# A change to a kernel

A Trainium2 kernel in raw Bass. Each change is traced through the code before it is run; then its result is given, and at the end why.

## The inputs

The reference program's inputs, by name, type and shape:

~~~text
x: float32 [6250, 256]
src: int32 [106250]
dst: int32 [106250]
edge_attr_128: float32 [106250, 128]
edge_weight1: float32 [106250, 1]
node_vec1: float32 [6250, 1]
node_vec1_n2: float32 [6250, 1]
L0_gnn_W1: float32 [256, 512]
L0_gnn_b1: float32 [512]
L0_gnn_g1: float32 [512]
L0_gnn_bt1: float32 [512]
L0_gnn_W2: float32 [512, 256]
L0_gnn_b2: float32 [256]
L0_gnn_g2: float32 [256]
L0_gnn_bt2: float32 [256]
L0_gnn_eps_gin: float32 []
L1_gnn_Wq: float32 [256, 256]
L1_gnn_bq: float32 [256]
L1_gnn_Wk: float32 [256, 256]
L1_gnn_bk: float32 [256]
L1_gnn_Wv: float32 [256, 256]
L1_gnn_bv: float32 [256]
L1_gnn_Wo: float32 [256, 256]
L1_gnn_bo: float32 [256]
L2_gnn_z_in: float32 [512, 256]
L2_gnn_z_out: float32 [512, 256]
L2_gnn_W_cent: float32 [1, 256]
L2_gnn_b_cent: float32 [256]
L2_gnn_W_vor: float32 [1, 256]
L2_gnn_b_vor: float32 [256]
L2_gnn_W_sum: float32 [128, 256]
L2_gnn_b_sum: float32 [256]
L3_gnn_W_in: float32 [256, 256]
L3_gnn_b_in: float32 [256]
L3_gnn_W_out: float32 [256, 256]
L3_gnn_b_out: float32 [256]
L3_gnn_W_ih: float32 [768, 512]
L3_gnn_b_ih: float32 [768]
L3_gnn_W_hh: float32 [768, 256]
L3_gnn_b_hh: float32 [768]
~~~

## The kernel

This version passes the check below. Parts that the changes do not touch are left out, as marked.

~~~python
import numpy as np
import concourse.bass as bass
from concourse import mybir
from contextlib import ExitStack
F32 = mybir.dt.float32
BF16 = mybir.dt.bfloat16
I32 = mybir.dt.int32
ALU = mybir.AluOpType
ACT = mybir.ActivationFunctionType
AX = mybir.AxisListType
P = 128
N, D, E, EA = 6250, 256, 106250, 128
# ... lines 13 to 16 left out
NW = -(-N // P)
NPAD = NW * P
TAIL = N - (NW - 1) * P
NC = -(-E // P) + 1
U = 16
IT = -(-(NC - 1 + NW - 1) // U)
STEPS = IT * U
# ... lines 24 to 28 left out
GROUPS = P // HEADS
# ... lines 30 to 46 left out
class Kit:
    pass
def sbuf(nc, ctx, name, shape, dt=F32):
# ... lines 50 to 53 left out
    def take(self, shape, dt=F32):
        words = int(np.prod(shape[1:])) * (2 if dt == BF16 else 4)
        words = -(-words // 4)
        part = self.region[0:shape[0], self.at:self.at + words]
# ... lines 58 to 66 left out
def psum(nc, ctx, name, shape, dt=F32):
    return ctx.enter_context(nc.psum_tensor(name, shape, dt))
def sems(nc, k, *names):
    new = [nc.alloc_semaphore(n) for n in names]
    k.stage_sems += new
    return new
def end_stage(nc, k):
    nc.clear_and_free_semaphores(k.stage_sems)
    k.stage_sems = []
    nc.all_engine_barrier()
# ... lines 77 to 86 left out
        room = Arena(k.big[:, :])
# ... lines 88 to 92 left out
        count = room.take([NW - 1, 1])
# ... lines 94 to 116 left out
        block = ctx.enter_context(nc.Block())
        @block.sync
        def _(sp):
            sp.dma_start(last_i[:, :], dst_rows[:, P - 1:P].rearrange("c o -> o c"),
                         allow_slow_non_contiguous=True).then_inc(s_last, 16)
            sp.dma_start(k.X, x_rows.rearrange("(w p) d -> p w d", p=P)).then_inc(s_x, 16)
            sp.dma_start(k.src_p, k.src_rows).then_inc(s_x, 16)
            sp.wait_ge(s_rel, 3 * RT)
            sp.dma_start(k.key_row[P:].rearrange("(t p e) -> p t e", p=P, e=P), key_f[:, :, :]).then_inc(s_rows, 16)
            sp.dma_start(k.key_row[P - 1:P].rearrange("(a b) -> a b", a=1), low_key[:, :]).then_inc(s_rows, 16)
            sp.wait_ge(s_rows, 32)
            sp.wait_ge(s_x, 32)
# ... lines 129 to 220 left out
    room = k.binning
    bin_i = room.take([P, NC], I32)
    bin_f = room.take([P, NC])
    count = room.take([NW, 2, NC // 2])
# ... lines 225 to 238 left out
    work = Kit()
    def sync(sp, s_sum):
        sp.wait_ge(s_fill, 3)
        for q in range(BIN_OCTS):
            sp.wait_ge(s_sum, q * OCT + 1)
            sp.dma_start(k.bin_rows[q * OCT * P:(q + 1) * OCT * P, :].rearrange("(p r) d -> p (r d)", p=P),
                         fill.rearrange("p r d -> p (r d)")).then_inc(s_filled, 16)
        sp.wait_ge(s_filled, 16 * BIN_OCTS)
# ... lines 247 to 274 left out
        def step(s):
            if COUNT_AT + 2 <= s < COUNT_AT + 2 + 4 * OCTS and s % 4 == 2:
                count_bins((s - COUNT_AT - 2) // 4)
            if s == LINE_AT + 8:
                first_chunks()
            if s == LINE_AT + 16:
                windows()
            if PLACE_AT + 2 <= s < PLACE_AT + 2 + 4 * OCTS and s % 4 == 2:
                rank((s - PLACE_AT - 2) // 4)
# ... lines 284 to 338 left out
        def step(s):
            if COUNT_AT <= s < COUNT_AT + 4 * OCTS and s % 4 == 0:
                mark(0, (s - COUNT_AT) // 4)
            if s - LINE_AT in lines:
                lines[s - LINE_AT]()
            if PLACE_AT <= s < PLACE_AT + 4 * OCTS and s % 4 == 0:
                mark(1, (s - PLACE_AT) // 4)
            if PLACE_AT + 5 <= s < PLACE_AT + 5 + 4 * OCTS and s % 4 == 1:
                place((s - PLACE_AT - 5) // 4)
# ... lines 348 to 351 left out
        part = bin_i
# ... lines 353 to 361 left out
    work.sync, work.tensor, work.vector, work.finish = sync, tensor, vector, finish
# ... lines 363 to 366 left out
        room = Arena(k.side)
# ... lines 368 to 370 left out
        s_zero, s_hot, s_sum, s_acc = sems(nc, k, *(f"l0_{n}" for n in ("zero", "hot", "sum", "acc")))
        s_row, row0 = k.s_row, k.rows_before
        k.rows_before += 16 * IT
        work = bin_positions(nc, k, ctx, room)
        block = ctx.enter_context(nc.Block())
        @block.gpsimd
        def _(pool):
            for s in range(STEPS):
                u = s % U
                if u % QUAD == 0 and s >= U:
                    pool.wait_ge(s_sum, s + QUAD - U)
                pool.indirect_dma_start(ring[:, u, 0:D], None, table, bass.IndirectOffsetOnAxis(
                    ap=k.idx[:, s:s + 1], axis=0)).then_inc(s_row[u], 16)
        @block.sync
        def _(sp):
            work.sync(sp, s_sum)
        @block.tensor
        def _(pe):
            beside = work.tensor(pe)
            pe.wait_ge(s_zero, 1)
            for s in range(STEPS):
                u = s % U
                pe.wait_ge(s_row[u], row0 + 16 * (s // U + 1))
                pe.wait_ge(s_hot, s + 1)
                if s >= 4:
                    pe.wait_ge(s_acc, s - 3)
                pe.matmul(sums[u % 4][:, 0:width], onehot[:, u % HALF, :], ring[:, u, 0:width],
                          start=True, stop=True).then_inc(s_sum, 1)
                beside(s)
# ... lines 400 to 423 left out
def node_window(w):
    return bass.ds(w * D, D)
# ... lines 426 to 435 left out
    for turn in range(0, (NW - 1 - lead) // PLACES):
        for part in range(PLACES):
# ... lines 438 to 441 left out
def early(w, n):
    return isinstance(w, int) and w < n
# ... lines 444 to 485 left out
def gin_mlp(nc, k, a):
    with ExitStack() as ctx:
        g = Kit()
        room = Arena(k.side)
# ... lines 490 to 499 left out
        part = room.take([P, 2, D])
# ... lines 501 to 511 left out
        gates = room.take([P, 4, D])
# ... lines 513 to 523 left out
        s_line, s_gate, s_both = sems(nc, k, "ng_line", "ng_gate", "ng_both")
        s_sent = sems(nc, k, "ng_sent0", "ng_sent1")
        combine, turn, copy_turned, hidden, s_t = gin_front(nc, k, g, "gina", s_stat)
        with nc.Block() as block:
# ... lines 528 to 549 left out
            def _(pool):
                def add_gates(w, slot, nodes):
                    pool.wait_ge(s_gate, w + 1)
                    if not early(w, 2):
                        pool.wait_ge(s_sent[slot], (w - slot) * 8)
                    pool.tensor_tensor(both[:, slot, :], gates[:, slot * 2, :], gates[:, slot * 2 + 1, :],
                                       ALU.add).then_inc(s_both, 1)
                over_windows(pool, (add_gates, 0))
            @block.vector
            def _(dve):
# ... lines 560 to 564 left out
                def measure(w, slot, nodes):
                    dve.wait_ge(s_t, w + 3)
                    for m in range(4):
                        ins = dve.bn_stats(stats[:, m, bass.ds(w * 6, 6)], g.tps[slot][:, m * P:m * P + nodes])
# ... lines 569 to 592 left out
            def _(pe):
                turn_z, hidden_t = turn(pe), hidden(pe)
                pe.wait_ge(s_w, 16 * 15)
                over_windows(pe, (turn_z, 0), (hidden_t, 1))
            @block.scalar
            def _(act):
                def gate(w, slot, nodes):
                    act.wait_ge(s_line, w * 2 + 2)
                    act.activation(gates[:, slot * 2:slot * 2 + 2, :], gates[:, slot * 2:slot * 2 + 2, :],
                                   ACT.Sigmoid).then_inc(s_gate, 1)
                over_windows(act, (gate, 2), (copy_turned(act), 0))
                act.wait_ge(s_norm1, 4)
                act.activation(root1[:, :], moments[:, :, 1], ACT.Sqrt, bias=k.eps[:, 0:1]).then_inc(s_root, 1)
        combine, turn, copy_turned, hidden, s_t = gin_front(nc, k, g, "ginb", s_act1)
        with nc.Block() as block:
            @block.gpsimd
            def _(pool):
                pool.memset(total[:, :], 0.0).then_inc(s_tot, 2)
                def column_sums(w, slot, nodes):
                    pool.wait_ge(s_usq, w + 1)
                    pool.wait_ge(s_tot, w * 2 + 2)
                    pool.sem_inc(s_tick, 1)
                    pool.tensor_tensor(total[0:nodes, 0:D], total[0:nodes, 0:D], k.acc[0:nodes, sum_window(w)],
                                       ALU.add).then_inc(s_tot, 1)
                    pool.tensor_tensor(total[0:nodes, D:2 * D], total[0:nodes, D:2 * D], squares[0:nodes, slot, :],
                                       ALU.add).then_inc(s_tot, 1)
                over_windows(pool, (column_sums, 4))
# ... lines 620 to 651 left out
            def _(act):
                act.sem_inc(s_act1, 2)
                def activate(w, slot, nodes):
                    act.wait_ge(s_t, w + 3)
                    act.wait_ge(s_x, w + 1)
                    for m in range(4):
                        ins = act.activation(act1[:, slot, m * P:(m + 1) * P], g.tps[slot][:, m * P:(m + 1) * P],
# ... lines 659 to 670 left out
            def _(pe):
                pe.sem_inc(s_x, 2)
                turn_z, hidden_t = turn(pe), hidden(pe)
                def product(w, slot, nodes):
                    pe.wait_ge(s_act1, w + 3)
                    pe.wait_ge(s_u, w + 1)
                    for m in range(4):
                        ins = pe.matmul(ups[slot][:, 0:D], act1[:, slot, m * P:(m + 1) * P], w2[:, m, :],
# ... lines 679 to 686 left out
def gin_close_and_project(nc, k, a):
    with ExitStack() as ctx:
        room = Arena(k.sims[:, 2 * D:])
# ... lines 690 to 693 left out
        turned = room.take([P, 2, D])
        kv = room.take([P, 2, 2 * D])
        part = room.take([P, 2, D])
# ... lines 697 to 701 left out
        s_w, s_part, s_res, s_mom, s_root, s_inv, s_new, s_kept, s_zps, s_zt, s_qkv, s_kv, s_tick = sems(
# ... lines 703 to 705 left out
        block = ctx.enter_context(nc.Block())
        @block.sync
        def _(sp):
            sp.dma_start(wq[:, :, :], a["wq_t"].rearrange("(c p) m -> p c m", p=P)).then_inc(s_w, 16)
            sp.dma_start(wkv[:, :, 0:D], a["wk_t"].rearrange("(c p) m -> p c m", p=P)).then_inc(s_w, 16)
            sp.dma_start(wkv[:, :, D:], a["wv_t"].rearrange("(c p) m -> p c m", p=P)).then_inc(s_w, 16)
            for n, name in enumerate(("L1_gnn_bq", "L1_gnn_bk", "L1_gnn_bv")):
                sp.dma_start(bias[:, n * D:(n + 1) * D], a[name].to_broadcast([P, D])).then_inc(s_w, 16)
            def send(w, slot, nodes):
                sp.wait_ge(s_kv, w + 1)
                sp.dma_start(k.kv_rows[bass.ds(w * P, P), :], kv[:, slot, :]).then_inc(s_out[slot], 16)
            over_windows(sp, (send, 0))
            sp.wait_ge(s_out[0], 16 * (NW + 1) // 2)
            sp.wait_ge(s_out[1], 16 * (NW // 2))
# ... lines 720 to 749 left out
        def _(pool):
            def norm(w, slot, nodes):
                here = part[:, slot, :]
                pool.wait_ge(s_new, w + 1)
                pool.sem_inc(s_tick, 1)
                pool.tensor_tensor(here, k.acc[:, sum_window(w)], k.norm2[:, 0:D], ALU.mult).then_inc(s_part, 1)
                pool.wait_ge(s_part, w * 2 + 1)
                pool.tensor_tensor(here, here, k.norm2[:, D:2 * D], ALU.add).then_inc(s_part, 1)
            over_windows(pool, (norm, 0))
        @block.tensor
        def _(pe):
# ... lines 761 to 763 left out
            def turn(w, slot, nodes):
                pe.wait_ge(s_new, w + 3)
                pe.wait_ge(s_zt, w + 1)
                for c in range(2):
                    ins = pe.transpose(zps[slot][:, c * P:(c + 1) * P], new[:, slot, c * P:(c + 1) * P], k.ident[:, :])
                ins.then_inc(s_zps, 1)
            def project(w, slot, nodes):
# ... lines 771 to 778 left out
                for c in range(2):
                    ins = pe.matmul(kps[slot][:, :], turned[:, slot, c * P:(c + 1) * P], wkv[:, c, :], start=(c == 0),
# ... lines 781 to 798 left out
def edge_scores(nc, k):
    with ExitStack() as ctx:
        room = Arena(k.acc)
# ... lines 802 to 813 left out
        block = ctx.enter_context(nc.Block())
        @block.gpsimd
        def _(pool):
            for s in range(STEPS):
                u = s % U
                if u % QUAD == 0:
                    pool.wait_ge(s_prod, s + QUAD)
                    pool.wait_ge(s_stored, s + QUAD)
                pool.indirect_dma_start(ring[:, u, :], None, k.kv_rows, bass.IndirectOffsetOnAxis(
                    ap=k.idx[:, s:s + 1], axis=0)).then_inc(s_row[u], 16)
# ... lines 824 to 839 left out
        def _(pe):
            def turn(it, u):
# ... lines 842 to 857 left out
        def _(act):
            act.sem_inc(s_hot, 4)
            for it in range(0, IT):
                for u in range(U):
                    act.wait_ge(s_turn, it * U + (HALF + u + 1))
                    act.wait_ge(s_q, it * U + (u + 1))
                    act.copy(onehot[:, u % 4, :], tps[u % 4][:, 0:P]).then_inc(s_hot, 1)
# ... lines 865 to 900 left out
        pool.indirect_dma_start(k.bin_rows, bass.IndirectOffsetOnAxis(ap=k.place[:, c:c + 1], axis=0),
                                k.staging[:, g % 2, j, :], None).then_inc(k.s_spread[g % 2], 16)
def softmax_weights(nc, k):
    T = 5
    STEPS_OF_SCAN = 9
    with ExitStack() as ctx:
        room = Arena(k.big[:, 0:NW * AW + NW * D - 2 * OCT * ER])
# ... lines 908 to 921 left out
        s_key, s_mask, s_stage, s_turn, s_in, s_c, s_edge, s_row, s_col, s_back, s_bturn, s_out = sems(
# ... lines 923 to 929 left out
        block = ctx.enter_context(nc.Block())
        @block.gpsimd
        def _(pool):
            for g in range(EARLY_OCTS):
                spread_oct(pool, k, g)
        @block.sync
        def _(sp):
            sp.dma_start(one, keys(0)).then_inc(s_key, 16)
            sp.dma_start(two, keys(-1)).then_inc(s_key, 16)
            for g in range(EARLY_OCTS // 2):
                load_oct(sp, k, g)
            sp.wait_ge(s_c, STEPS_OF_SCAN)
            sp.dma_start(three, keys(0)).then_inc(s_key, 16)
            sp.dma_start(two, keys(1)).then_inc(s_key, 16)
            for g in range(EARLY_OCTS // 2, EARLY_OCTS + 2):
                load_oct(sp, k, g)
# ... lines 946 to 962 left out
        def _(pe):
            pe.sem_inc(s_turn, T)
            def turn(base):
# ... lines 966 to 981 left out
        def _(dve):
# ... lines 983 to 999 left out
            def scan(n, out, key, near, data, lead, tail, done):
# ... lines 1001 to 1025 left out
                to, of = (slice(1, GROUPS), slice(0, GROUPS - 1)) if n == 0 else (slice(0, GROUPS - 1), slice(1, GROUPS))
# ... lines 1027 to 1047 left out
def weighted_sums(nc, k):
    with ExitStack() as ctx:
        room = Arena(k.side[:, 0:NW * D - 2 * OCT * ER])
# ... lines 1051 to 1054 left out
        s_hot, s_weight, s_side, s_sum, s_acc, s_zero = sems(
            nc, k, *(f"ws_{n}" for n in ("hot", "weight", "side", "sum", "acc", "zero")))
        s_v = sems(nc, k, *(f"ws_v{q}" for q in range(U // 2)))
        block = ctx.enter_context(nc.Block())
        @block.sync
        def _(sp):
            for s in range(0, STEPS, 2):
                u = s % U
                if s >= U:
                    sp.wait_ge(s_weight, s + 2 - U)
                sp.dma_start(ring[:, u:u + 2, :], k.v_edge[s * P:(s + 2) * P, :].rearrange(
                    "(s p) d -> p s d", p=P)).then_inc(s_v[u // 2], 16)
        @block.scalar
        def _(act):
            for s in range(STEPS):
                if s >= 4:
                    act.wait_ge(s_sum, s - 3)
                act.copy(weighted[:, s % 4, D:], k.sims[:, s * HEADS:(s + 1) * HEADS]).then_inc(s_side, 1)
                g = EARLY_OCTS + 2 + s // 10
                if s % 10 == 9 and g < OCTS:
                    load_oct(act, k, g)
        @block.gpsimd
        def _(pool):
            for g in range(EARLY_OCTS, OCTS):
                spread_oct(pool, k, g)
            for n in range(2):
                pool.wait_ge(k.s_spread[n], 16 * OCT * OCTS // 2)
        @block.tensor
        def _(pe):
            for s in range(STEPS):
                pe.wait_ge(s_weight, s + 1)
                pe.wait_ge(s_side, s + 1)
                pe.wait_ge(s_hot, s + 1)
                if s >= 4:
                    pe.wait_ge(s_acc, s - 3)
                pe.matmul(sums[s % 4][:, 0:AW], onehot[:, s % HALF, :], weighted[:, s % 4, :],
                          start=True, stop=True).then_inc(s_sum, 1)
# ... lines 1092 to 1126 left out
def attr_sums(nc, k):
    RING = 3
    with ExitStack() as ctx:
        room = Arena(k.sims)
# ... lines 1131 to 1134 left out
        s_one, s_src, s_rel, s_hot, s_sum, s_acc, s_zero = sems(
# ... lines 1136 to 1138 left out
        block = ctx.enter_context(nc.Block())
        @block.sync
        def _(sp):
            for q in range(BIN_OCTS):
                if q >= RING:
                    sp.wait_ge(s_sum, (q - RING + 1) * OCT)
                    sp.wait_ge(s_src, 2 * (q - RING + 1))
                sp.dma_start(ring[:, q % RING, :, 0:ER], k.bin_rows[q * OCT * P:(q + 1) * OCT * P, :].rearrange(
                    "(p r) d -> p r d", p=P)).then_inc(s_in[q % RING], 16)
        @block.tensor
        def _(pe):
            pe.wait_ge(s_one, 1)
            for s in range(STEPS):
                q, r = s // OCT, s % OCT
                if r == 0:
                    pe.wait_ge(s_in[q % RING], 16 * (q // RING + 1))
                pe.wait_ge(s_hot, s + 1)
                if s >= 4:
                    pe.wait_ge(s_acc, s - 3)
                pe.matmul(sums[s % 4][:, 0:EW], onehot[:, s % HALF, :], ring[:, q % RING, r, 2:2 + EW],
                          start=True, stop=True).then_inc(s_sum, 1)
        @block.vector
        def _(dve):
# ... lines 1162 to 1173 left out
            def add(s, win):
                dve.wait_ge(s_sum, s + 1)
                if s:
                    dve.wait_ge(s_acc, s)
                here = acc[:, bass.ds(win * EW, EW)]
                dve.tensor_tensor(here, sums[s % 4][:, 0:EW], here, ALU.add).then_inc(s_acc, 1)
# ... lines 1180 to 1192 left out
def attend_close(nc, k, a):
    S = 4
    with ExitStack() as ctx:
        room = Arena(k.sims)
        wo = room.take([P, 2, D])
# ... lines 1198 to 1204 stand in the diff
        stats = room.take([P, S * 2 * 9])
        gates = room.take([P, S, D])
        sets = Arena(k.side[:, NW * EW:])
        attr = k.attr_acc.rearrange("p w d -> p (w d)")
        z = sets.take([P, S * 2, D])
        b_sum = sets.take([P, D])
        agg = sets.take([P, S, D])
        agg_t = room.take([P, S, D])
        part = sets.take([P, S, D])
        tps = [psum(nc, ctx, f"ac_t{i}", [P, 512]) for i in range(2)]
        ops = [psum(nc, ctx, f"ac_o{i}", [P, 512]) for i in range(2)]
        sps = [psum(nc, ctx, f"ac_s{i}", [P, 512]) for i in range(2)]
        pps = [psum(nc, ctx, f"ac_p{i}", [P, 512]) for i in range(2)]
        x = k.X.rearrange("p w d -> p (w d)")
        s_w, s_share, s_agg, s_turn, s_turned, s_out, s_part, s_mom1, s_mom2, s_root1, s_root2, s_inv1, s_inv2, s_two, \
# ... lines 1220 to 1227 stand in the diff
        over = lambda engine, *stages: over_windows(engine, *stages, slots=S)
        turns = lambda w, slot, per: (w - slot) * (16 * per // S)
        moments = lambda slot, n: stats[:, (slot * 2 + n) * 9:(slot * 2 + n) * 9 + 9]
        @block.sync
        def _(sp):
            sp.dma_start(wo[:, :, :], a["wo_t"].rearrange("(c p) m -> p c m", p=P)).then_inc(s_w, 16)
            sp.dma_start(bo[:, :], a["L1_gnn_bo"]).then_inc(s_w, 16)
            sp.dma_start(w_sum, a["L2_gnn_W_sum"]).then_inc(s_w, 16)
            sp.dma_start(b_sum, a["L2_gnn_b_sum"].to_broadcast([P, D])).then_inc(s_w, 16)
            def load(w, slot, nodes):
                if not early(w, S):
                    sp.wait_ge(s_proj, w - (S - 1))
                sp.dma_start(gates[:, slot, :], k.node_gates[bass.ds(w * P, P), :]).then_inc(s_gate[slot], 16)
            def send(w, slot, nodes):
                sp.wait_ge(s_new, w + 1)
                sp.dma_start(k.x3_rows[bass.ds(w * P, P), :], x[:, node_window(w)]).then_inc(s_sent, 16)
            over(sp, (load, 0), (send, 6))
            sp.wait_ge(s_sent, 16 * NW)
        @block.gpsimd
        def _(pool):
            def fetch(w, slot, nodes):
                pool.wait_ge(s_index, 2)
                if not early(w, S):
                    pool.wait_ge(s_proj, w - (S - 1))
                pool.sem_inc(s_tick, 1)
                for n, table in enumerate((a["L2_gnn_z_in"], a["L2_gnn_z_out"])):
                    pool.indirect_dma_start(z[:, slot * 2 + n, :], None, table, bass.IndirectOffsetOnAxis(
                        ap=index[:, n, w:w + 1], axis=0)).then_inc(k.s_z[slot], 16)
            def add_fetched(w, slot, nodes):
                here = z[:, slot * 2, :]
                pool.wait_ge(k.s_z[slot], turns(w, slot, 2) + 32)
# ... lines 1259 to 1265 stand in the diff
        def _(pe):
            pe.wait_ge(s_w, 16 * 4)
            def turn(w, slot, nodes):
                pe.wait_ge(s_agg, w + 1)
                if not early(w, 2):
                    pe.wait_ge(s_turned, w - 1)
                for c in range(2):
                    ins = pe.transpose(tps[slot % 2][:, c * P:(c + 1) * P], agg[:, slot, c * P:(c + 1) * P], k.ident[:, :])
                ins.then_inc(s_turn, 1)
            def project(w, slot, nodes):
                pe.wait_ge(s_turned, w + 1)
                if not early(w, 2):
                    pe.wait_ge(s_part, (w - 2) * 2 + 1)
                for c in range(2):
                    pe.matmul(ops[slot % 2][:, 0:D], agg_t[:, slot, c * P:(c + 1) * P], wo[:, c, :], start=(c == 0), stop=False)
                pe.matmul(ops[slot % 2][:, 0:D], k.ones[0:1, :], bo[:, :], start=False, stop=True).then_inc(s_out, 1)
            def turn_banks(w, slot, nodes):
                if not early(w, 2):
                    pe.wait_ge(s_bturned, w - 1)
# ... lines 1285 to 1297 stand in the diff
        def _(act):
            def copy_turned(w, slot, nodes):
                act.wait_ge(s_turn, w + 1)
                if not early(w, S):
                    act.wait_ge(s_out, w - (S - 1))
                act.copy(agg_t[:, slot, :], tps[slot % 2][:, 0:D]).then_inc(s_turned, 1)
                act.wait_ge(s_bturn, w + 1)
                if not early(w, S):
                    act.wait_ge(s_proj, w - (S - 1))
                act.copy(sum_t[:, slot, :], sps[slot % 2][:, 0:P]).then_inc(s_bturned, 1)
# ... lines 1308 to 1315 left out
            over(act, (second_root, 3), (first_root, 2), (copy_turned, 0))
        @block.vector
        def _(dve):
            dve.tensor_scalar(share[:, :, :], k.acc.rearrange("p (w d) -> p w d", d=AW)[:, :, D:], 0.5, None,
                              ALU.max).then_inc(s_share, 1)
            dve.tensor_scalar(quarter[:, :], k.eps[:, :], 0.25, None, ALU.mult).then_inc(s_share, 1)
            dve.wait_ge(s_share, 2)
            dve.reciprocal(share[:, :, :], share[:, :, :]).then_inc(s_share, 1)
            dve.tensor_copy(k.count_out[:, :], k.attr_acc[:, :, EA]).then_inc(s_count, 1)
            dve.tensor_scalar(index[:, 0, :], k.count_in[:, :], float(DEGMAX), None, ALU.min).then_inc(s_index, 1)
            dve.wait_ge(s_count, 1)
# ... lines 1327 to 1337 stand in the diff
                shares = share.rearrange("p w h -> p (w h)")[:, bass.ds(w * HEADS, HEADS)]
                dve.tensor_tensor(agg[:, slot, :].rearrange("p (h d) -> p h d", h=HEADS),
                                  k.acc[:, sum_window(w)].rearrange("p (h d) -> p h d", h=HEADS),
                                  shares.unsqueeze(2).to_broadcast([P, HEADS, HD]), ALU.mult).then_inc(s_agg, 1)
            def add(w, slot, nodes):
                dve.wait_ge(s_out, w + 1)
                dve.tensor_tensor(part[:, slot, :], ops[slot % 2][:, 0:D], x[:, node_window(w)], ALU.add).then_inc(s_part, 1)
            def measure_first(w, slot, nodes):
                dve.wait_ge(s_part, w * 2 + 1)
                dve.sem_inc(k.s_hold, 1)
                dve.bn_stats(moments(slot, 0)[:, 0:6], part[:, slot, :]).then_inc(s_part, 1)
# ... lines 1349 to 1352 left out
            def first_inverse(w, slot, nodes):
                st = moments(slot, 0)
                dve.wait_ge(s_root1, w + 1)
                dve.reciprocal(st[:, 8:9], st[:, 8:9]).then_inc(s_inv1, 1)
            def twice(w, slot, nodes):
                here, st = part[:, slot, :], moments(slot, 0)
                dve.wait_ge(s_inv1, w + 1)
                dve.tensor_scalar(here, here, st[:, 6:7], st[:, 8:9], ALU.subtract, ALU.mult).then_inc(s_two, 1)
            def add_terms(w, slot, nodes):
                here = part[:, slot, :]
                dve.wait_ge(s_two, w * 2 + 1)
                dve.wait_ge(s_proj, w + 1)
                dve.tensor_tensor(here, here, pps[slot % 2][:, 0:D], ALU.add).then_inc(s_term, 1)
            def measure_second(w, slot, nodes):
                dve.wait_ge(s_term, w + 1)
                dve.sem_inc(k.s_hold, 1)
                dve.bn_stats(moments(slot, 1)[:, 0:6], part[:, slot, :]).then_inc(s_two, 1)
# ... lines 1370 to 1373 left out
            def second_inverse(w, slot, nodes):
                st = moments(slot, 1)
                dve.wait_ge(s_root2, w + 1)
                dve.reciprocal(st[:, 8:9], st[:, 8:9]).then_inc(s_inv2, 1)
            def close(w, slot, nodes):
                st = moments(slot, 1)
# ... lines 1380 to 1389 stand in the diff
    w.hidden = room.take([P, 2, H3])
    w.ways = room.take([P, 4, H3])
    w.ways_bias = room.take([P, 2, H3])
# ... lines 1393 to 1449 stand in the diff
    state = room.take([P, 2, D])
    turned = room.take([P, 4 * P])
    gates = room.take([P, 4 * D])
    bias = room.take([P, 4 * D])
    bias_hh = room.take([P, 2 * D])
    tps = psum(nc, ctx, "gp_t", [P, 512])
    gps = [psum(nc, ctx, f"gp_g{i}", [P, 512]) for i in range(2)]
    s_b, s_bias, s_rows, s_turn, s_turned, s_mm, s_gate, s_out = sems(
        nc, k, *(f"gp_{n}" for n in ("b", "bias", "rows", "turn", "turned", "mm", "gate", "out")))
    s_state = sems(nc, k, "gp_state0", "gp_state1")
    work = Kit()
    def sync(sp):
        sp.dma_start(bias[:, 0:H3], k.gate_bias[0].to_broadcast([P, H3])).then_inc(s_b, 16)
        sp.dma_start(bias[:, H3:], k.gate_bias[1][:, 2 * D:].to_broadcast([P, D])).then_inc(s_b, 16)
        sp.dma_start(bias_hh[:, :], k.gate_bias[1][:, 0:2 * D].to_broadcast([P, 2 * D])).then_inc(s_b, 16)
        for it in range(NW + 1):
# ... lines 1466 to 1469 left out
            if it:
                sp.wait_ge(s_gate, it * 6)
                sp.dma_start(k.gate_rows[(it - 1) * P:it * P, :], gates).then_inc(s_out, 16)
        sp.wait_ge(s_out, 16 * NW)
    half, last = slice(0, 2 * D), slice(2 * D, H3)
    def vector(dve):
# ... lines 1476 to 1478 left out
        def bias_of(it, way, part, before):
            dve.wait_ge(s_gate, it * 6 + before)
            dve.scalar_tensor_tensor(out=gates[:, part], in0=w.ways_bias[:, way, part],
                                     scalar=w.met[:, way, it:it + 1], in1=gates[:, part], op0=ALU.mult,
                                     op1=ALU.add).then_inc(s_gate, 1)
        def step(it, u):
            if u == 10:
                dve.wait_ge(s_mm, it * 2 + 1)
                if it:
                    dve.wait_ge(s_out, it * 16)
                dve.tensor_tensor(gates[:, half], gps[0][:, :], bias[:, half], ALU.add).then_inc(s_gate, 1)
            if u in (11, 12):
                bias_of(it, u - 11, half, u - 10)
            if u == 14:
                dve.wait_ge(s_mm, it * 2 + 2)
                dve.tensor_tensor(gates[:, 2 * D:], gps[1][:, :], bias[:, 2 * D:], ALU.add).then_inc(s_gate, 1)
# ... lines 1495 to 1497 left out
        return step
    def tensor(pe):
        def step(it, u):
            if u == 4:
# ... lines 1502 to 1505 left out
                for n in range(4):
                    left = rows if n < 2 else state[:, it % 2, :]
                    ins = pe.transpose(tps[:, n * P:(n + 1) * P], left[:, n % 2 * P:(n % 2 + 1) * P], k.ident[:, :])
                ins.then_inc(s_turn, 1)
            if 6 <= u < 14:
                bank, c = (u - 6) // 4, (u - 6) % 4
                left = turned[:, c * P:(c + 1) * P]
                right = w.ways[:, 2 + c, :] if c < 2 else w.hidden[:, c - 2, :]
                if c == 0:
                    pe.wait_ge(s_turned, it + 1)
                    if it:
                        pe.wait_ge(s_gate, it * 6 - (5 if bank == 0 else 2))
                if bank == 0:
                    ins = pe.matmul(gps[0][:, :], left, right[:, 0:2 * D], start=(c == 0), stop=(c == 3))
                else:
                    at = 0 if c < 2 else D
                    ins = pe.matmul(gps[1][:, at:at + D], left, right[:, 2 * D:], start=(c % 2 == 0), stop=(c % 2 == 1))
# ... lines 1523 to 1529 stand in the diff
                act.wait_ge(s_turn, it)
                act.sem_inc(k.s_hold, 1)
            act.activation(rows, k.acc[:, sum_window(it)], ACT.Copy, scale=w.share[:, 1, it:it + 1]).then_inc(s_rows, 1)
            act.wait_ge(s_turn, it + 1)
# ... lines 1534 to 1542 stand in the diff
        onehot = room.take([P, HALF, P])
        sums = [psum(nc, ctx, f"l3_sums{i}", [P, 512]) for i in range(4)]
# ... lines 1545 to 1551 stand in the diff
        def _(pool):
            for t in range(2 * STEPS):
                u, s = t % U, t % STEPS
                index = k.idx2 if t < STEPS else k.idx
                if u % QUAD == 0 and t >= U:
                    pool.wait_ge(s_sum, t + QUAD - U)
                pool.indirect_dma_start(ring[:, u, :], None, k.x3_rows, bass.IndirectOffsetOnAxis(
# ... lines 1559 to 1570 stand in the diff
                pe.wait_ge(s_row[u], row0 + 16 * (t // U + 1))
                pe.wait_ge(s_hot, t + 1)
                if t >= 4:
# ... lines 1574 to 1579 stand in the diff
        def _(dve):
            def hot(t):
                node = (k.rel2 if t < STEPS else k.dst)[:, t % STEPS:t % STEPS + QUAD]
                if t >= HALF:
                    dve.wait_ge(s_sum, t + QUAD - HALF)
                compare(dve, k, onehot[:, t % HALF:t % HALF + QUAD, :], None, node).then_inc(s_hot, QUAD)
            def add(t, win):
                here = k.acc[:, bass.ds(win * AW, D)] if t < STEPS else inward[:, bass.ds(win * D, D)]
                dve.wait_ge(s_sum, t + 1)
                if t:
                    dve.wait_ge(s_acc, t)
# ... lines 1591 to 1603 stand in the diff
                    hot(t + QUAD)
                add(t, win[u])
                if 0 <= it < NW:
                    beside(it, u)
def gru_close(nc, k, a):
    w = k.gate
    S = 4
    GROUP = 4
    with ExitStack() as ctx:
        room = Arena(k.side)
# ... lines 1614 to 1616 left out
        gates = room.take([P, S, 4 * D])
        part = room.take([P, S, D])
# ... lines 1619 to 1622 left out
        tps = [psum(nc, ctx, f"gr_t{i}", [P, 512]) for i in range(2)]
        gps = [psum(nc, ctx, f"gr_g{i}", [P, 2 * 512]) for i in range(2)]
        inward = k.X.rearrange("p w d -> p (w d)")
        x = k.big[:, 0:NW * D]
        s_mean, s_turn, s_turned, s_mm, s_gate, s_cand, s_tanh, s_new, s_mom, s_kept, s_root, s_inv, s_done, \
            s_out = sems(nc, k, *(f"gr_{n}" for n in (
                "mean", "turn", "turned", "mm", "gate", "cand", "tanh", "new", "mom", "kept", "root", "inv",
                "done", "out")))
        s_in = sems(nc, k, *(f"gr_in{i}" for i in range(S)))
        block = ctx.enter_context(nc.Block())
        over = lambda engine, *stages: over_windows(engine, *stages, slots=S)
        turns = lambda w_, slot: (w_ - slot) * (32 // S)
        @block.sync
        def _(sp):
            def load(w_, slot, nodes):
                if not early(w_, S):
                    sp.wait_ge(s_mom, w_ - (S - 1))
                sp.dma_start(gates[:, slot, :],
                             k.gate_rows[bass.ds(w_ * P, P), :]).then_inc(s_in[slot], 16)
                sp.dma_start(old[:, slot, :], k.x3_rows[bass.ds(w_ * P, P), :]).then_inc(s_in[slot], 16)
# ... lines 1643 to 1651 left out
        def _(pe):
            def turn(w_, slot, nodes):
# ... lines 1654 to 1656 left out
                for c in range(2):
                    ins = pe.transpose(tps[slot % 2][:, c * P:(c + 1) * P], mean[:, slot, c * P:(c + 1) * P], k.ident[:, :])
                ins.then_inc(s_turn, 1)
            def products(w_, slot, nodes):
                pe.wait_ge(s_turned, w_ + 1)
                for lo, hi, used, count in ((0, 2 * D, s_gate, 1), (2 * D, H3, s_cand, 3)):
# ... lines 1663 to 1665 left out
                    for c in range(2):
                        ins = pe.matmul(out, mean_t[:, slot, c * P:(c + 1) * P], w.ways[:, c, lo:hi], start=(c == 0),
                                        stop=(c == 1 and lo > 0))
                    if lo == 0:
                        pe.wait_ge(s_in[slot], turns(w_, slot) + 32)
                        ins = pe.matmul(out, k.ident[:, :], gates[:, slot, lo:hi], start=False, stop=True)
# ... lines 1672 to 1732 left out
def build(nc, k, a):
    with ExitStack() as ctx:
        k.ctx = ctx
# ... lines 1736 to 1746 left out
        k.X = k.xs[:, :, :]
        k.big = sbuf(nc, ctx, "big", [P, NW * AW + NW * D])
        k.acc = k.big[:, 0:NW * AW]
        k.side = k.big[:, NW * AW:NW * AW + NW * D]
        k.sims = sbuf(nc, ctx, "sims", [P, STEPS * HEADS])[:, :]
        k.dst = sbuf(nc, ctx, "dst_tab", [P, ROWS])
        k.count_in = sbuf(nc, ctx, "count_in", [P, NW])
        k.count_out = sbuf(nc, ctx, "count_out", [P, NW])
# ... lines 1755 to 1761 left out
        k.binning = Arena(k.sims)
# ... lines 1763 to 1765 left out
        k.attr_acc = k.side[:, 0:NW * EW].rearrange("p (w d) -> p w d", d=EW)
        k.ident = sbuf(nc, ctx, "ident", [P, P])
# ... lines 1768 to 1774 left out
        k.s_row = [nc.alloc_semaphore(f"s_row{u}") for u in range(U)]
# ... lines 1776 to 1780 left out
        end_stage(nc, k)
        first_gather(nc, k, a["x"])
        end_stage(nc, k)
        gin_mlp(nc, k, a)
        end_stage(nc, k)
        gin_close_and_project(nc, k, a)
        end_stage(nc, k)
        edge_scores(nc, k)
        end_stage(nc, k)
        softmax_weights(nc, k)
        end_stage(nc, k)
        weighted_sums(nc, k)
        end_stage(nc, k)
        attr_sums(nc, k)
# ... lines 1795 to 1803 stand in the diff
def padded(rows, shape, fill):
    out = np.full(shape, fill, rows.dtype)
    out.reshape((-1,) + rows.shape[1:])[:rows.shape[0]] = rows
    return out
def kernel(**inputs):
# ... lines 1809 to 1830 left out
    for name in ("in", "out"):
        lay[f"L3_gnn_W_{name}"] = host[f"L3_gnn_W_{name}"]
        lay[f"L3_gnn_b_{name}"] = host[f"L3_gnn_b_{name}"].reshape(-1, 1)
    for name in ("ih", "hh"):
        lay[f"w_{name}_t"] = np.ascontiguousarray(host[f"L3_gnn_W_{name}"].T)
# ... lines 1836 to 1845 left out
~~~

## The check

Each version is built for the chip and then run in the instruction-level simulator with its race detector on. The run must end, and the outputs must be finite and agree with the reference within bounds. A version can fail by a data race, a semaphore race, a deadlock, NaN or inf, wrong values, a read of memory that it has not written, or a refusal by the build. The simulator fills memory that was never written with NaN and refuses most reads of bytes that still belong to an earlier tile.

## Change 1, to the kernel above

~~~diff
--- before.py
+++ after.py
@@ -1198,7 +1198,6 @@
         w_sum = room.take([P, D])
         bo = room.take([1, D])
         sum_t = room.take([P, S, P])
-        degree = room.take([P, S, P])
         index = room.take([P, 2, NW], I32)
         quarter = room.take([P, 1])
         share = room.take([P, NW, HEADS])
@@ -1220,8 +1219,8 @@
             s_new, s_sent = sems(nc, k, *(f"ac_{n}" for n in (
                 "w", "share", "agg", "turn", "turned", "out", "part", "mom1", "mom2", "root1", "root2", "inv1", "inv2",
                 "two", "new", "sent")))
-        s_count, s_index, s_diag, s_bturn, s_bturned, s_proj, s_term, s_tick, s_fetched = sems(
-            nc, k, *(f"nt_{n}" for n in ("count", "index", "diag", "turn", "turned", "proj", "term", "tick",
+        s_count, s_index, s_bturn, s_bturned, s_proj, s_term, s_tick, s_fetched = sems(
+            nc, k, *(f"nt_{n}" for n in ("count", "index", "turn", "turned", "proj", "term", "tick",
                                          "fetched")))
         s_gate = sems(nc, k, *(f"nt_gate{i}" for i in range(S)))
         block = ctx.enter_context(nc.Block())
@@ -1259,7 +1258,9 @@
                 pool.sem_inc(s_tick, 1)
                 pool.tensor_tensor(here, here, z[:, slot * 2 + 1, :], ALU.add).then_inc(s_fetched, 1)
                 pool.wait_ge(s_gate[slot], turns(w, slot, 1) + 16)
-                pool.wait_ge(s_fetched, w * 2 + 1)
+                pool.scalar_tensor_tensor(out=gates[:, slot, :], in0=b_sum, scalar=k.count_out[:, w:w + 1],
+                                          in1=gates[:, slot, :], op0=ALU.mult, op1=ALU.add).then_inc(s_fetched, 1)
+                pool.wait_ge(s_fetched, w * 3 + 2)
                 pool.tensor_tensor(here, here, gates[:, slot, :], ALU.add).then_inc(s_fetched, 1)
             over(pool, (fetch, 0), (add_fetched, 1))
         @block.tensor
@@ -1285,13 +1286,11 @@
                 pe.transpose(sps[slot % 2][:, 0:P], attr[:, w * EW:w * EW + EA], k.ident[:, :]).then_inc(s_bturn, 1)
             def project_sums(w, slot, nodes):
                 pe.wait_ge(s_bturned, w + 1)
-                pe.wait_ge(s_diag, w + 1)
-                pe.wait_ge(s_fetched, w * 2 + 2)
+                pe.wait_ge(s_fetched, w * 3 + 3)
                 if not early(w, 2):
                     pe.wait_ge(s_term, w - 1)
                 out = pps[slot % 2][:, 0:D]
                 pe.matmul(out, sum_t[:, slot, :], w_sum[:, :], start=True, stop=False)
-                pe.matmul(out, degree[:, slot, :], b_sum, start=False, stop=False)
                 pe.matmul(out, k.ident[:, :], z[:, slot * 2, :], start=False, stop=True).then_inc(s_proj, 1)
             over(pe, (turn, 0), (project, 1), (turn_banks, 0), (project_sums, 2))
         @block.scalar
@@ -1327,11 +1326,6 @@
             dve.tensor_scalar(index[:, 1, :], k.count_out[:, :], float(DEGMAX), None, ALU.min).then_inc(s_index, 1)
             dve.wait_ge(s_share, 3)
             dve.wait_ge(s_w, 16 * 4)
-            def count(w, slot, nodes):
-                if not early(w, S):
-                    dve.wait_ge(s_proj, w - (S - 1))
-                dve.tensor_scalar(degree[:, slot, :], k.ident[:, :], k.count_out[:, bass.ds(w, 1)], None,
-                                  ALU.mult).then_inc(s_diag, 1)
             def divide(w, slot, nodes):
                 if not early(w, S):
                     dve.wait_ge(s_turn, w - (S - 1))
@@ -1380,10 +1374,12 @@
                 dve.wait_ge(s_inv2, w + 1)
                 dve.tensor_scalar(x[:, node_window(w)], part[:, slot, :], st[:, 6:7], st[:, 8:9], ALU.subtract,
                                   ALU.mult).then_inc(s_new, 1)
-            over(dve, (count, 0), (first_inverse, 3), (divide, 0), (twice, 3), (add, 2), (add_terms, 3),
+            over(dve, (first_inverse, 3), (divide, 0), (twice, 3), (add, 2), (add_terms, 3),
                  (measure_first, 2), (second_inverse, 4), (measure_second, 3), (first_moments, 2), (close, 4),
                  (second_moments, 3))
 H3 = 3 * D
+FOLD_AT = 36
+CLEAR_TURN = IT - NW
 def gate_weights(k):
     w = Kit()
     room = Arena(k.sims)
@@ -1393,57 +1389,66 @@
     w.share = room.take([P, 2, NW])
     w.met = room.take([P, 2, NW])
     return w
-def fold_weights(nc, k, a):
-    w = k.gate = gate_weights(k)
-    with ExitStack() as ctx:
-        room = Arena(k.side)
-        w_ih = room.take([P, 4, H3])
-        w_dir = room.take([P, 4, D])
-        b_dir = room.take([P, 4])
-        b_wide = room.take([P, 4, P])
-        fps = [psum(nc, ctx, f"fw_{i}", [P, 2, 512]) for i in range(3)]
-        s_w, s_wide, s_mm, s_read, s_share = sems(nc, k, "fw_w", "fw_wide", "fw_mm", "fw_read", "fw_share")
-        block = ctx.enter_context(nc.Block())
-        jobs = [(way, part) for way in range(2) for part in range(3)]
-        @block.sync
-        def _(sp):
-            sp.dma_start(w_ih[:, :, :], a["w_ih_t"].rearrange("(c p) m -> p c m", p=P)).then_inc(s_w, 16)
-            for n, name in enumerate(("in", "out")):
-                sp.dma_start(w_dir[:, 2 * n:2 * n + 2, :],
-                             a[f"L3_gnn_W_{name}"].rearrange("(c p) m -> p c m", p=P)).then_inc(s_w, 16)
-                sp.dma_start(b_dir[:, 2 * n:2 * n + 2], a[f"L3_gnn_b_{name}"].rearrange("(c p) o -> p (c o)", p=P),
-                             allow_slow_non_contiguous=True).then_inc(s_w, 16)
-            sp.dma_start(w.hidden[:, :, :], a["w_hh_t"].rearrange("(c p) m -> p c m", p=P)).then_inc(s_w, 16)
-            sp.wait_ge(s_w, 16 * 6)
-        @block.tensor
-        def _(pe):
-            pe.wait_ge(s_w, 16 * 6)
-            pe.wait_ge(s_wide, 4)
-            for n, (way, part) in enumerate(jobs):
-                if n >= 3:
-                    pe.wait_ge(s_read, n - 2)
-                for lo, hi in ((0, 2 * D), (2 * D, H3)):
-                    for c in range(2):
-                        left = b_wide[:, way * 2 + c, :] if part == 2 else w_dir[:, way * 2 + c, part * P:(part + 1) * P]
-                        ins = pe.matmul(fps[n % 3][:, lo // (2 * D), 0:hi - lo], left, w_ih[:, way * 2 + c, lo:hi],
-                                        start=(c == 0), stop=(c == 1))
+def fold_weights(nc, k, a, gps):
+    w = k.gate
+    room = Arena(k.X.rearrange("p w d -> p (w d)"))
+    w_ih = room.take([P, 4, H3])
+    w_dir = room.take([P, 4, D])
+    b_dir = room.take([P, 4])
+    b_wide = room.take([P, 4, P])
+    s_w, s_wide, s_mm, s_read, s_share = sems(nc, k, "fw_w", "fw_wide", "fw_mm", "fw_read", "fw_share")
+    jobs = [(way, part) for way in range(2) for part in range(3)]
+    work = Kit()
+    def sync(sp):
+        sp.dma_start(w_ih[:, :, :], a["w_ih_t"].rearrange("(c p) m -> p c m", p=P)).then_inc(s_w, 16)
+        for n, name in enumerate(("in", "out")):
+            sp.dma_start(w_dir[:, 2 * n:2 * n + 2, :],
+                         a[f"L3_gnn_W_{name}"].rearrange("(c p) m -> p c m", p=P)).then_inc(s_w, 16)
+            sp.dma_start(b_dir[:, 2 * n:2 * n + 2], a[f"L3_gnn_b_{name}"].rearrange("(c p) o -> p (c o)", p=P),
+                         allow_slow_non_contiguous=True).then_inc(s_w, 16)
+        sp.dma_start(w.hidden[:, :, :], a["w_hh_t"].rearrange("(c p) m -> p c m", p=P)).then_inc(s_w, 16)
+    def tensor(pe):
+        def step(t):
+            n, part_of = (t - FOLD_AT) // 8, (t - FOLD_AT) % 8
+            if not 0 <= n < len(jobs) or part_of >= 4:
+                return
+            way, part = jobs[n]
+            h, c = part_of // 2, part_of % 2
+            lo, hi = ((0, 2 * D), (2 * D, H3))[h]
+            if n == 0 and part_of == 0:
+                pe.wait_ge(s_w, 16 * 6)
+                pe.wait_ge(s_wide, 4)
+            if c == 0 and n:
+                pe.wait_ge(s_read, 2 * n - 1 + h)
+            left = b_wide[:, way * 2 + c, :] if part == 2 else w_dir[:, way * 2 + c, part * P:(part + 1) * P]
+            ins = pe.matmul(gps[h][:, 0:hi - lo], left, w_ih[:, way * 2 + c, lo:hi], start=(c == 0), stop=(c == 1))
+            if c == 1:
                 ins.then_inc(s_mm, 1)
-        @block.scalar
-        def _(act):
-            for n, (way, part) in enumerate(jobs):
-                act.wait_ge(s_mm, n + 1)
-                to = w.ways_bias[:, way, :] if part == 2 else w.ways[:, way * 2 + part, :]
-                act.copy(to, fps[n % 3][:, :, :].rearrange("p b d -> p (b d)")[:, 0:H3]).then_inc(s_read, 1)
-        @block.vector
-        def _(dve):
-            dve.wait_ge(s_w, 16 * 6)
-            for n in range(4):
+        return step
+    def scalar(act):
+        for n, (way, part) in enumerate(jobs):
+            to = w.ways_bias[:, way, :] if part == 2 else w.ways[:, way * 2 + part, :]
+            for h, (lo, hi) in enumerate(((0, 2 * D), (2 * D, H3))):
+                act.wait_ge(s_mm, 2 * n + 1 + h)
+                act.copy(to[:, lo:hi], gps[h][:, 0:hi - lo]).then_inc(s_read, 1)
+    def vector(dve):
+        def step(t):
+            n = t - FOLD_AT + 8
+            if n == 0:
+                dve.wait_ge(s_w, 16 * 6)
+            if 0 <= n < 4:
                 dve.tensor_scalar(b_wide[:, n, :], k.ones[:, :], b_dir[:, n:n + 1], None, ALU.mult).then_inc(s_wide, 1)
-            for n, count in enumerate((k.count_in, k.count_out)):
-                dve.tensor_scalar(w.met[:, n, :], count[:, :], 1.0, None, ALU.min)
-                dve.tensor_scalar(w.share[:, n, :], count[:, :], 1.0, None, ALU.max).then_inc(s_share, 1)
-            dve.wait_ge(s_share, 2)
-            dve.reciprocal(w.share[:, :, :], w.share[:, :, :])
+            if n in (4, 5):
+                count = (k.count_in, k.count_out)[n - 4]
+                dve.tensor_scalar(w.met[:, n - 4, :], count[:, :], 1.0, None, ALU.min)
+                dve.tensor_scalar(w.share[:, n - 4, :], count[:, :], 1.0, None, ALU.max).then_inc(s_share, 1)
+            if n == 6:
+                dve.wait_ge(s_share, 2)
+                dve.reciprocal(w.share[:, :, :], w.share[:, :, :]).then_inc(s_share, 1)
+        return step
+    work.sync, work.tensor, work.scalar, work.vector = sync, tensor, scalar, vector
+    work.s_share, work.s_read = s_share, s_read
+    return work
 def gate_parts(nc, k, ctx, room):
     w = k.gate
     rows = room.take([P, D])
@@ -1523,7 +1528,8 @@
                 if c == 3:
                     ins.then_inc(s_mm, 1)
         return step
-    def scalar(act, s_acc):
+    def scalar(act, s_acc, s_share):
+        act.wait_ge(s_share, 3)
         act.wait_ge(s_acc, STEPS)
         for it in range(NW):
             if it:
@@ -1534,9 +1540,9 @@
             if it:
                 act.wait_ge(s_mm, it * 2)
             act.copy(turned, tps[:, :]).then_inc(s_turned, 1)
-    work.sync, work.vector, work.tensor, work.scalar = sync, vector, tensor, scalar
+    work.sync, work.vector, work.tensor, work.scalar, work.gps = sync, vector, tensor, scalar, gps
     return work
-def last_gathers(nc, k):
+def last_gathers(nc, k, a):
     with ExitStack() as ctx:
         room = Arena(k.side)
         ring = room.take([P, U, D])
@@ -1545,7 +1551,9 @@
         s_hot, s_sum, s_acc, s_clear = sems(nc, k, *(f"l3_{n}" for n in ("hot", "sum", "acc", "clear")))
         s_row, row0 = k.s_row, k.rows_before
         k.rows_before += 2 * 16 * IT
+        k.gate = gate_weights(k)
         work = gate_parts(nc, k, ctx, room)
+        fold = fold_weights(nc, k, a, work.gps)
         inward = k.X.rearrange("p w d -> p (w d)")
         block = ctx.enter_context(nc.Block())
         @block.gpsimd
@@ -1559,12 +1567,15 @@
                     ap=index[:, s:s + 1], axis=0)).then_inc(s_row[u], 16)
         @block.sync
         def _(sp):
+            fold.sync(sp)
             work.sync(sp)
         @block.scalar
         def _(act):
-            work.scalar(act, s_acc)
+            fold.scalar(act)
+            work.scalar(act, s_acc, fold.s_share)
         @block.tensor
         def _(pe):
+            fold_beside = fold.tensor(pe)
             beside = work.tensor(pe)
             for t in range(2 * STEPS):
                 u, it = t % U, (t - STEPS) // U
@@ -1574,6 +1585,7 @@
                     pe.wait_ge(s_acc, t - 3)
                 pe.matmul(sums[u % 4][:, 0:D], onehot[:, u % HALF, :], ring[:, u, :],
                           start=True, stop=True).then_inc(s_sum, 1)
+                fold_beside(t)
                 if 0 <= it < NW:
                     beside(it, u)
         @block.vector
@@ -1591,13 +1603,17 @@
                 dve.tensor_tensor(here, sums[t % 4][:, 0:D], here, ALU.add).then_inc(s_acc, 1)
             hot(0)
             dve.memset(k.acc[:, :], 0.0)
+            fold_beside = fold.vector(dve)
             beside = work.vector(dve)
             for t in range(2 * STEPS):
                 u, it = t % U, (t - STEPS) // U
                 if u == 0:
                     win = load_steps(nc, dve, k.bin_win if t < STEPS else k.win, t % STEPS // U, NW - 1)
-                if u == 3 and t // U < NW:
-                    dve.memset(inward[:, node_window(t // U)], 0.0).then_inc(s_clear, 1)
+                if u == 3 and CLEAR_TURN <= t // U < IT:
+                    if t // U == CLEAR_TURN:
+                        dve.wait_ge(fold.s_read, 12)
+                    dve.memset(inward[:, node_window(t // U - CLEAR_TURN)], 0.0).then_inc(s_clear, 1)
+                fold_beside(t)
                 if t == STEPS:
                     dve.wait_ge(s_clear, NW)
                 if u % QUAD == 0 and t + QUAD < 2 * STEPS:
@@ -1795,9 +1811,7 @@
         end_stage(nc, k)
         attend_close(nc, k, a)
         end_stage(nc, k)
-        fold_weights(nc, k, a)
-        end_stage(nc, k)
-        last_gathers(nc, k)
+        last_gathers(nc, k, a)
         end_stage(nc, k)
         gru_close(nc, k, a)
         end_stage(nc, k)
~~~

### Trace

1. Hunks, in order.
 - `attend_close`: `degree` and `s_diag` go.
 - Pool gains a `scalar_tensor_tensor` over `b_sum`, `k.count_out` and `gates`; `s_fetched` now counts 3 per window.
 - PE loses the degree matmul and waits for `w * 3 + 3`.
 - DVE loses the `count` stage.
 - `fold_weights` becomes a side job of `last_gathers`, with scratch in `k.X` and PSUM in `gps`. Its semaphores are `s_w`, `s_wide`, `s_mm`, `s_read` and `s_share`.
 - `scalar` in `gate_parts` waits for `s_share` 3.
 - The clears of `inward` move to turns 6 and later.
 - `build` drops one stage.

2. Count of `s_fetched`. Window 0: the z add makes 1, the new instruction 2, `wait_ge(s_fetched, w * 3 + 2)` waits for 2, and the last add makes 3. Window 1 goes 4, 5, wait 5, 6. Window 48 goes 145, 146, wait 146, 147. PE waits for 3, 6 and 147. The new instruction touches `gates`, the neighbour before it touches z, so they do not overlap, and the wait covers both before the third reads them. The counts agree.

3. Operands of the new instruction. `b_sum` is [P, D], the scalar is [P, 1], and `gates[:, slot, :]` is [P, D], all in SBUF and fp32, so the ban on PSUM for GpSimd is not touched. The Trainium skill does not say whether this opcode is refused on GpSimd. `w:w + 1` has the same form as the index slice in `fetch`.

4. Who writes `k.count_out` before Pool reads it? DVE copies it with `s_count`, waits `dve.wait_ge(s_count, 1)`, then writes the second index with `s_index` reaching 2. Pool's `fetch` starts with `pool.wait_ge(s_index, 2)`. Ordered.

5. Who fills `gates` slot 0? SP loads it with `s_gate[0]`, and Pool waits for `turns(0, 0, 1) + 16` = 16. At w=4 the wait is 4*(16/4)+16 = 32, wait difference (w - slot)=4 times 4 gives 16, plus 16. SP's refill waits for `s_proj` at w - 3 = 1, after PE consumed z, which followed Pool's last read of the slot. Closed.

6. Who fills `b_sum`? SP issues `sp.dma_start(b_sum, ...).then_inc(s_w, 16)` as the fourth weight load. Previously its only reader was the PE matmul behind `pe.wait_ge(s_w, 16 * 4)`. Now Pool reads it. Does Pool wait for `s_w`? The whole Pool block stands on the page: `fetch` waits for `s_index` and, from w=4, `s_proj`. `add_fetched` waits for `k.s_z[slot]`, `s_gate[slot]` and `s_fetched`. None is `s_w`.

7. Is there an indirect edge for window 0? With stages (fetch, 0) and (add_fetched, 1), Pool runs fetch(0), fetch(1), add_fetched(0). Both fetches are early, so no `s_proj` wait occurs. `s_index` reaches 2 in DVE before the line `dve.wait_ge(s_w, 16 * 4)`, so it carries nothing about `s_w`. `s_z[0]` comes from Pool's own gathers. `s_gate[0]` >= 16 comes from a load that SP issued after `b_sum`, without any SP wait for `s_w` between them.

8. Does the later load on the same SP queue prove the earlier one landed? The Trainium skill's page on DMA bandwidth and descriptors says completion is not FIFO per issuing engine, and that only the full 16 means all data landed. The loads do spread over the same engines for 128 partitions, and strongly ordered increments might cover both when both use all 16. The b_sum source is a broadcast of one row to [P, D] and the gate source is [128, D]; both have an outer size of 128, so k may be 16 for both. This makes stale data unlikely on the chip, but no wait names the load. The read of `b_sum` at w=0 stays without a wait on `s_w` ahead of it.

9. Fold scratch. `k.X` holds 49*256 = 12544 words; 3072 + 1024 + 4 + 512 = 4612 fit. `attend_close` waits for `s_sent` 16*NW, so the stores of x are done before the overlay, and the stage barrier follows.

10. Clears. NC=832, IT = ceil(879/16) = 55, STEPS=880, CLEAR_TURN=6. Turns 6 to 54 give 49 clears, windows 0 to 48, and `s_clear` reaches 49 before t=880. The first clear, at t=99, waits for `s_read` 12. The last fold matmul is at t = 36+40+3 = 79, and both its halves are read by ACT as counts 11 and 12. The scratch is finished with; the six DMAs were waited for by DVE at t=28.

11. Fold PSUM. Job n half h waits for 2n-1+h: job 1 needs 1 then 2, job 3 needs 5 then 6, job 5 needs 9 then 10. ACT's reads give exactly those counts for the same bank. `sums` 4, `tps` 1 and `gps` 2 make 7 banks. The gate work starts after t=880 behind `s_turned`, issued by ACT after all fold reads.

12. Fold progress. DVE makes `b_wide` at t=28..31; PE needs them at t=36 and runs with `s_acc` t-3, so DVE reaches t=31 without needing PE's step 36. At t=99 DVE waits for fold step 79, which PE can reach: `hot` and `add` through t=98 are already issued. No cycle.

13. `w.share`: DVE waits for 2, the reciprocal makes 3, ACT waits for 3. `w.met` is written ahead of the counted instructions on DVE, and the wait for 2 covers it by queue order. `w.ways_bias` for DVE is covered by `s_read` 12. `w.hidden` for PE is covered by `s_w` 96.

14. Weighing. The overlapped fold holds together. The moved read of `b_sum` lost the `s_w` wait that the PE had. A detector that follows semaphores may report the DMA write against the Pool read. NaN from an early read is possible but ranks lower. Forecast: a data race on `b_sum`.

Verdict before the run: it fails with a data race (chance of passing: 15 in 100).

### Result

The version was refused by the build.

~~~text
ValueError: I-94640: Engine Pool is invalid for TensorScalarPtr instruction. Must be DVE. A scalar_tensor_tensor runs only on the Vector engine (DVE), and the compiler refuses the program. Use nc.vector.scalar_tensor_tensor
  line 1227, in <lambda>: over = lambda engine, *stages: over_windows(engine, *stages, slots=S)
  line 435, in over_windows: place(n)
  line 433, in place: function(n - lag, (n - lag) % slots, TAIL if n - lag == NW - 1 else P)
  line 1261, in add_fetched: pool.scalar_tensor_tensor(out=gates[:, slot, :], in0=b_sum, scalar=k.count_out[:, w:w + 1],
~~~

## Trying a fix

The build refuses the instruction that line 1261 of `add_fetched` adds: `scalar_tensor_tensor` becomes a TensorScalarPtr instruction, which the message allows on DVE only. Lines 1227, 435 and 433 are only the window walk that reaches it. Step 3 left this opcode open. Steps 6 and 7 also found that Pool never waits for `s_w` before its read of `b_sum`. A repair has to weigh `b_sum` on an allowed engine; this one does so behind `s_w` 64 and the gate load. DVE already passes both `dve.wait_ge(s_w, 16 * 4)` and `s_count` 1, so a DVE stage mends the refusal and puts the read behind `s_w`; Pool products would need a temporary and another wait. The other printed `scalar_tensor_tensor`, in `bias_of`, is on DVE.

~~~diff
--- before.py
+++ after.py
@@ -1220,6 +1220,6 @@
                 "w", "share", "agg", "turn", "turned", "out", "part", "mom1", "mom2", "root1", "root2", "inv1", "inv2",
                 "two", "new", "sent")))
-        s_count, s_index, s_bturn, s_bturned, s_proj, s_term, s_tick, s_fetched = sems(
-            nc, k, *(f"nt_{n}" for n in ("count", "index", "turn", "turned", "proj", "term", "tick",
+        s_count, s_index, s_weigh, s_bturn, s_bturned, s_proj, s_term, s_tick, s_fetched = sems(
+            nc, k, *(f"nt_{n}" for n in ("count", "index", "weigh", "turn", "turned", "proj", "term", "tick",
                                          "fetched")))
         s_gate = sems(nc, k, *(f"nt_gate{i}" for i in range(S)))
@@ -1258,8 +1258,6 @@
                 pool.sem_inc(s_tick, 1)
                 pool.tensor_tensor(here, here, z[:, slot * 2 + 1, :], ALU.add).then_inc(s_fetched, 1)
-                pool.wait_ge(s_gate[slot], turns(w, slot, 1) + 16)
-                pool.scalar_tensor_tensor(out=gates[:, slot, :], in0=b_sum, scalar=k.count_out[:, w:w + 1],
-                                          in1=gates[:, slot, :], op0=ALU.mult, op1=ALU.add).then_inc(s_fetched, 1)
-                pool.wait_ge(s_fetched, w * 3 + 2)
+                pool.wait_ge(s_weigh, w + 1)
+                pool.wait_ge(s_fetched, w * 2 + 1)
                 pool.tensor_tensor(here, here, gates[:, slot, :], ALU.add).then_inc(s_fetched, 1)
             over(pool, (fetch, 0), (add_fetched, 1))
@@ -1287,5 +1285,5 @@
             def project_sums(w, slot, nodes):
                 pe.wait_ge(s_bturned, w + 1)
-                pe.wait_ge(s_fetched, w * 3 + 3)
+                pe.wait_ge(s_fetched, w * 2 + 2)
                 if not early(w, 2):
                     pe.wait_ge(s_term, w - 1)
@@ -1327,4 +1325,8 @@
             dve.wait_ge(s_share, 3)
             dve.wait_ge(s_w, 16 * 4)
+            def weigh(w, slot, nodes):
+                dve.wait_ge(s_gate[slot], turns(w, slot, 1) + 16)
+                dve.scalar_tensor_tensor(out=gates[:, slot, :], in0=b_sum, scalar=k.count_out[:, bass.ds(w, 1)],
+                                         in1=gates[:, slot, :], op0=ALU.mult, op1=ALU.add).then_inc(s_weigh, 1)
             def divide(w, slot, nodes):
                 if not early(w, S):
@@ -1375,5 +1377,5 @@
                 dve.tensor_scalar(x[:, node_window(w)], part[:, slot, :], st[:, 6:7], st[:, 8:9], ALU.subtract,
                                   ALU.mult).then_inc(s_new, 1)
-            over(dve, (first_inverse, 3), (divide, 0), (twice, 3), (add, 2), (add_terms, 3),
+            over(dve, (weigh, 0), (first_inverse, 3), (divide, 0), (twice, 3), (add, 2), (add_terms, 3),
                  (measure_first, 2), (second_inverse, 4), (measure_second, 3), (first_moments, 2), (close, 4),
                  (second_moments, 3))
~~~

DVE now weighs `b_sum` behind `s_w`, and Pool adds the result after `s_weigh`. `s_fetched` returns to two counts per window. The new risk is a cycle: `weigh` of window 4 needs a load behind `s_proj` 1, which PE reaches with DVE's windows 0 to 2; the removed `count` stage had the same dependence at the same place. SP's refill stays ordered behind Pool's read. What remains is a hidden fault in the overlapped fold. Chance of passing: 82 in 100.

The patched version passed the check.

The run confirms the patched version: the build accepts it and the check passes; it was not run on a chip. The patch cures the refusal and gives up only the Pool placement of the multiply-add. The run did not test the `s_w` edge alone. The temporary that the try says Pool products would need does not have to be a new tile: once the z add has finished, `z[:, slot * 2 + 1, :]` can hold the product.

## Why change 1 failed

The rule comes from the builder's own message: this opcode belongs to the Vector engine. The refusal comes before any simulation, and it names the engine and the instruction, not a shape or a semaphore value.

Before the change the degree term never met the rule. DVE scaled `k.ident` by the count with `dve.tensor_scalar`, and PE multiplied the result by `b_sum`, behind `pe.wait_ge(s_w, 16 * 4)`. Pool's only arithmetic on the z and gate tiles was plain `tensor_tensor` adds.

On a chip. The build refuses this version, so no program exists and nothing reaches a chip.

The trace in hindsight. Step 3 is where the forecast went wrong. It checked shapes, memory and dtype, left open whether Pool takes the opcode, and moved on. Step 14 no longer weighs that question, although a refusal by the build comes before any race report, so it forecasts the wrong kind of failure.

The printed code gave a warning. Its only earlier call of this kind is `dve.scalar_tensor_tensor` in `bias_of`, while the printed Pool arithmetic is `pool.tensor_tensor`. That does not prove the rule, but it marks the call as new for its engine.

The lack of an `s_w` wait on Pool, found in steps 6 to 8, stands in the code. Whether the race detector would report it was not run. The patched version does not have it, because `dve.wait_ge(s_w, 16 * 4)` precedes the stage `weigh` on DVE. The counts recomputed in steps 2, 5 and 9 to 12 hold.

To carry over. When a change puts an opcode on an engine where the printed kernel never uses it, settle whether that engine accepts the opcode before tracing semaphores. In particular, `scalar_tensor_tensor` is refused on Pool.
